# A change to a kernel

A Trainium2 kernel in Tile. Each change is traced through the code before it is run; then its result is given, and at the end why.

## The inputs

The reference program's inputs, by name, type and shape:

~~~text
x: float32 [4, 512, 288]
cond_1152: float32 [4, 288]
L0_cond_P: float32 [288, 64]
L0_cond_W: float32 [2016, 288]
L0_cond_b: float32 [2016]
L1_cond_W_qkv: float32 [288, 864]
L1_cond_b_qkv: float32 [864]
L1_cond_W_proj: float32 [288, 288]
L1_cond_b_proj: float32 [288]
L1_cond_W_fc1: float32 [288, 1152]
L1_cond_b_fc1: float32 [1152]
L1_cond_W_fc2: float32 [1152, 288]
L1_cond_b_fc2: float32 [288]
L1_cond_W_ada: float32 [288, 1728]
L1_cond_b_ada: float32 [1728]
L2_cond_w_qkv: float32 [288, 864]
L2_cond_b_qkv: float32 [864]
L2_cond_w_proj: float32 [288, 288]
L2_cond_b_proj: float32 [288]
L2_cond_qn_g: float32 [18]
L2_cond_qn_b: float32 [18]
L2_cond_kn_g: float32 [18]
L2_cond_kn_b: float32 [18]
L2_cond_w1: float32 [288, 1152]
L2_cond_b1: float32 [1152]
L2_cond_w2: float32 [1152, 288]
L2_cond_b2: float32 [288]
L2_cond_w_ada: float32 [288, 1728]
L2_cond_b_ada: float32 [1728]
L3_cond_w_adaln: float32 [288, 1728]
L3_cond_b_adaln: float32 [1728]
L3_cond_w_qkv: float32 [288, 864]
L3_cond_b_qkv: float32 [864]
L3_cond_w_proj: float32 [288, 288]
L3_cond_b_proj: float32 [288]
L3_cond_w_gate: float32 [288, 4]
L3_cond_w1: float32 [4, 288, 1152]
L3_cond_b1: float32 [4, 1152]
L3_cond_w2: float32 [4, 1152, 288]
L3_cond_b2: float32 [4, 288]
~~~

## The kernel

This version passes the check below. Parts that the changes do not touch are left out, as marked.

~~~python
import itertools
from contextlib import ExitStack
import concourse.bass as bass
import concourse.tile as tile
from concourse import mybir
from concourse._compat import with_exitstack
from concourse.masks import make_identity
F32 = mybir.dt.float32
AF = mybir.ActivationFunctionType
ALU = mybir.AluOpType
AX = mybir.AxisListType
PSUM = bass.MemoryType.PSUM
B, T, C = 4, 512, 288
NT = 4
KC, KP = 3, 96
H, HD, HS = 16, 18, 32
NG = 4
FF = 1152
NF = FF // 128
NE = 4
D = 64
NSK = D * (D - 1) // 2
SQUARINGS = 16
ORDER = 10
SCALE = HD ** -0.5
DIAG = 1e-30
@with_exitstack
def cond_seq_kernel(ctx: ExitStack, tc: tile.TileContext, a: dict, out: bass.AP):
    nc = tc.nc
    pinned = [False]
    def pe(ins):
        return tc.keep_in_program_order(ins) if pinned[0] else ins
    def matmul(*args, **kw):
        return pe(nc.tensor.matmul(*args, **kw))
    def transpose(*args):
        return pe(nc.tensor.transpose(*args))
    dma = nc.sync.dma_start
    ctx.enter_context(nc.allow_non_contiguous_dma(reason="small vectors and padded heads"))
    const = ctx.enter_context(tc.tile_pool(name="const", bufs=1))
    wattn = ctx.enter_context(tc.tile_pool(name="wattn", bufs=2))
    wmlp = ctx.enter_context(tc.tile_pool(name="wmlp", bufs=1))
    ps = ctx.enter_context(tc.tile_pool(name="ps", bufs=2, space=PSUM))
    def pmm(name):
        return ps.tile([128, 512], F32, tag="mm", name=name)
    def pbig(name):
        return ps.tile([128, 2, 512], F32, tag="big", name=name)
    def pacc(name):
        return ps.tile([128, 512], F32, tag="acc", name=name)
    def row(v):
        return v.rearrange("(o n) -> o n", o=1)
    P_in = const.tile([KP, KC, D], F32, name="P_in")
    dma(P_in, a["L0_cond_P"].rearrange("(k p) d -> p k d", p=KP))
    cond = const.tile([B, C], F32, name="cond")
    nc.scalar.dma_start(cond, a["cond_1152"])
    x = []
    for b in range(B):
        xb = const.tile([128, NT, C], F32, name=f"x{b}")
        nc.scalar.dma_start(xb, a["x"][b].rearrange("(p j) c -> p j c", j=NT))
        x.append(xb)
    ident = const.tile([128, 128], F32, name="ident")
    make_identity(nc, ident)
    ones = const.tile([1, 128], F32, name="ones")
    nc.gpsimd.memset(ones, 1.0)
    eps6 = const.tile([128, 1], F32, name="eps6")
    nc.gpsimd.memset(eps6, 1e-6)
    eps5 = const.tile([128, 1], F32, name="eps5")
    nc.gpsimd.memset(eps5, 1e-5)
    bcast = const.tile([H, NG, 128], F32, name="bcast")
    nc.gpsimd.memset(bcast, 0.0)
# ... lines 70 to 75 left out
    sumsel = const.tile([128, NG, H], F32, name="sumsel")
# ... lines 77 to 83 left out
    ones18 = const.tile([128, 1], F32, name="ones18")
    nc.vector.tensor_reduce(ones18, sumsel[:, 0, 0:4], AX.X, ALU.add)
    def head_mask(t, width, val):
        nc.gpsimd.memset(t, val)
        for base, mult in ((0, 1), (HD - 1, -1)):
            nc.gpsimd.affine_select(
                out=t, in_=t, compare_op=ALU.is_ge, fill=0.0, base=base,
                pattern=[[-mult * HS, 4], [0, width]], channel_multiplier=mult,
            )
    varsel = const.tile([128, 4, HS], F32, name="varsel")
    head_mask(varsel, HS, 1.0 / HD)
    def feat_tile(pool, name):
        t = pool.tile([KP + 1, KC, T], F32, name=name)
        nc.gpsimd.memset(t[KP:KP + 1, KC - 1, :], 1.0)
        return t
    hT = [feat_tile(const, f"hT{i}") for i in range(2)]
    def kk(k):
        return KP + 1 if k == KC - 1 else KP
    def mm_c(o, lhs, rhs):
        for k in range(KC):
            matmul(o, lhs(k, kk(k)), rhs(k, kk(k)), start=(k == 0), stop=(k == KC - 1))
    WA, WM = [], []
    def load(t, src):
        tc.keep_in_program_order(dma(t, src))
    def load_attn(l, w_qkv, b_qkv, w_proj, b_proj):
        w_qkv, b_qkv, w_proj, b_proj = a[w_qkv], a[b_qkv], a[w_proj], a[b_proj]
        wqk = wattn.tile([KP + 1, KC, 2, H, HS], F32, tag="wqk", name=f"wqk{l}")
        nc.gpsimd.memset(wqk.rearrange("p k s h r -> p (k s h r)"), 0.0)
        nc.gpsimd.memset(wqk[KP:KP + 1, KC - 1, 1, :, HD:HD + 1], 1.0)
        wv = wattn.tile([KP + 1, KC, C], F32, tag="wv", name=f"wv{l}")
        wp = wattn.tile([128, NG, C], F32, tag="wp", name=f"wp{l}")
        nc.gpsimd.memset(wp, 0.0)
        for s in range(2):
            cols = slice(s * C, (s + 1) * C)
            for k in range(KC):
                load(wqk[0:KP, k, s, :, 0:HD],
                     w_qkv[k * KP:(k + 1) * KP, cols].rearrange("p (h d) -> p h d", d=HD))
            load(wqk[KP:KP + 1, KC - 1, s, :, 0:HD], row(b_qkv[cols]).rearrange("o (h d) -> o h d", d=HD))
        load(wv[0:KP], w_qkv[:, 2 * C:3 * C].rearrange("(k p) n -> p k n", p=KP))
        load(wv[KP:KP + 1, KC - 1, :], row(b_qkv[2 * C:3 * C]))
        w4 = w_proj.rearrange("(g h d) n -> h d g n", g=NG, d=HD)
        for h in range(4):
            load(wp[h * HS:h * HS + HD], w4[h])
        load(wp[HD:HD + 1, 0, :], row(b_proj))
        return wqk, wv, wp
    def load_mlp(l, w1, b1, w2, b2=None, pool=None):
        w1, b1, w2 = (a[v] if isinstance(v, str) else v for v in (w1, b1, w2))
        pool = pool or wmlp
        t1 = pool.tile([KP + 1, KC, FF], F32, tag="w1", name=f"w1_{l}")
        load(t1[0:KP], w1.rearrange("(k p) n -> p k n", p=KP))
        load(t1[KP:KP + 1, KC - 1, :], row(b1))
        t2 = pool.tile([128, NF, C], F32, tag="w2", name=f"w2_{l}")
        load(t2, w2.rearrange("(f p) n -> p f n", p=128))
        if b2 is None:
            return t1, t2, None
        t3 = pool.tile([1, C], F32, tag="b2", name=f"b2_{l}")
        load(t3, row(a[b2]))
        return t1, t2, t3
    sc = const.tile([B, C], F32, name="sc")
    nc.scalar.activation(sc, cond, AF.Silu)
    scT = const.tile([KP + 1, KC, B], F32, name="scT")
# ... lines 145 to 148 left out
    nc.vector.tensor_copy(scT[0:KP].rearrange("p k b -> p (k b)"), pt[:KP, :KC * B])
    modT = []
    grow = const.tile([6 * B, C], F32, name="grow")
    def to_featT(dst, b, src, scale=None, bias=None):
        for k in range(KC):
            p = pmm(f"p_t{b}_{k}")
            for j in range(NT):
                transpose(p[:KP, j * 128:(j + 1) * 128], src[j][:, k * KP:(k + 1) * KP], ident)
            if scale is None:
                nc.scalar.copy(dst[0:KP, k, :], p[:KP, :])
            else:
                nc.scalar.activation(dst[0:KP, k, :], p[:KP, :], AF.Identity,
                                     bias=bias[:, k, b:b + 1], scale=scale[:, k, b:b + 1])
            yield
    with tc.tile_pool(name="l0", bufs=1) as l0, tc.tile_pool(name="l0w", bufs=2) as l0w, \
            tc.tile_pool(name="scratch", bufs=1, space=bass.MemoryType.DRAM) as scratch:
        X = l0.tile([D, 2 * D], F32, name="X")
        At = l0.tile([D, C], F32, name="At")
        Wt = l0.tile([D, D], F32, name="Wt")
        pt = pmm("p_G")
        for k in range(KC):
            matmul(pt[:D, :D], P_in[:, k, :], P_in[:, k, :], start=(k == 0), stop=(k == KC - 1))
        nc.vector.scalar_tensor_tensor(X[:, :D], ident[:D, :D], DIAG, pt[:D, :D], ALU.mult, ALU.add)
        nc.vector.tensor_copy(X[:, D:], ident[:D, :D])
        pt = pmm("p_At")
        for k in range(KC):
            transpose(pt[:D, k * KP:(k + 1) * KP], P_in[:, k, :], ident[:KP, :KP])
        nc.vector.tensor_copy(Wt, pt[:D, :D])
        nc.scalar.copy(At, pt[:D, :C])
        minus = l0.tile([D, D], F32, name="minus")
        nc.gpsimd.memset(minus, -1.0)
        nc.gpsimd.affine_select(out=minus, in_=minus, compare_op=ALU.is_gt, fill=0.0, base=0,
                                pattern=[[-1, D]], channel_multiplier=1)
        U = l0.tile([KP, KC, D], F32, name="U")
        QT = l0.tile([D, C], F32, name="QT")
        Fm = l0.tile([D, D], F32, name="Fm")
        Nm = l0.tile([D, D], F32, name="Nm")
        Rh = l0.tile([D, D], F32, name="Rh")
        Hs = l0.tile([D, D], F32, name="Hs")
        def to_all(name, i, src):
            p = pbig(name)[:D, 0, :src.shape[-1]]
            matmul(p, ident[:D, i:i + 1].to_broadcast([D, D]), src, start=True, stop=True)
            return p
        dve = tc.keep_in_program_order
        def gram_step(i):
            bc = to_all(f"g_bc{i}", i, X[:, i:i + D + 1])
            rn = l0w.tile([D, 1], F32, tag="rn", name=f"rn{i}")
            dve(nc.vector.reciprocal(rn, bc[:, 0:1]))
            dve(nc.vector.scalar_tensor_tensor(Fm[:, i:i + 1], X[:, i:i + 1], rn, minus[:, i:i + 1],
                                               ALU.mult, ALU.mult))
            dve(nc.vector.scalar_tensor_tensor(X[:, i + 1:i + D + 1], bc[:, 1:], Fm[:, i:i + 1],
                                               X[:, i + 1:i + D + 1], ALU.mult, ALU.add))
            nc.scalar.activation(Nm[:, i:i + 1], bc[:, 0:1], AF.Sqrt, scale=0.25)
            nc.gpsimd.tensor_mul(Rh[:, i:i + 1], Fm[:, i:i + 1], Nm[:, i:i + 1])
        def sign_step(i):
# ... lines 204 to 208 left out
            st = l0w.tile([D, 4], F32, tag="st", name=f"st{i}")
# ... lines 210 to 215 left out
        def skew_and_exp():
            yield
            WT = l0.tile([KP + 1, KC, NSK + 1], F32, name="WT")
# ... lines 219 to 221 left out
            for g in range(4):
                wr = l0w.tile([126, 4, C], F32, tag="wr", name=f"wr{g}")
# ... lines 224 to 237 left out
            vs = l0.tile([128, 504], F32, name="vs")
            vd = scratch.tile([B, NSK + 8], F32, name="vd")
# ... lines 240 to 244 left out
            up = l0.tile([128, 2, D], F32, name="up")
# ... lines 246 to 264 left out
            S = l0.tile([128, 4, D], F32, name="S")
# ... lines 266 to 269 left out
            yield
            def products(name, left, right):
                p = pacc(name)
                for m in range(4):
                    for h in range(2):
                        r = slice(h * D, (h + 1) * D)
                        matmul(p[r, m * D:(m + 1) * D], left[r, (m + 2) % 4, :], right[r, m, :],
                                         start=True, stop=True)
                return p[:, :4 * D]
            E = S
            for n in range(ORDER, 1, -1):
                p = products(f"p_ser{n}", S, E)
                yield
                E = l0w.tile([128, 4, D], F32, tag="E", name=f"ser{n}")
# ... lines 284 to 286 left out
            for n in range(SQUARINGS):
                p = products(f"p_sq{n}", E, E)
                yield
                E2 = l0w.tile([128, 4, D], F32, tag="E", name=f"sq{n}")
                dve(nc.vector.scalar_tensor_tensor(E2.rearrange("i m j -> i (m j)"), E.rearrange("i m j -> i (m j)"),
                                                   2.0, p, ALU.mult, ALU.add))
                E = E2
                yield
            Eb = l0.tile([D, B, D], F32, name="Eb")
# ... lines 296 to 298 left out
        def modulations():
            md = l0.tile([128, C], F32, name="md")
            nc.gpsimd.memset(md, 0.0)
            was = {}
            def load(n):
                w, bias = (("L1_cond_W_ada", "L1_cond_b_ada"), ("L2_cond_w_ada", "L2_cond_b_ada"),
                           ("L3_cond_w_adaln", "L3_cond_b_adaln"))[n // 2]
                wa = was[n] = l0w.tile([KP + 1, KC, 3 * C], F32, tag="wa", name=f"wa{n}", bufs=2)
                cols = slice(n % 2 * 3 * C, (n % 2 + 1) * 3 * C)
                nc.scalar.dma_start(wa[0:KP], a[w][:, cols].rearrange("(k p) n -> p k n", p=KP))
                nc.scalar.dma_start(wa[KP:KP + 1, KC - 1, :], row(a[bias][cols]))
# ... lines 310 to 312 left out
            for n in range(6):
                l, half = divmod(n, 2)
                if half == 0:
                    mt = const.tile([KP, 4, KC, B], F32, name=f"modT{l}")
                    gr = l0w.tile([B, 2, C], F32, tag="gr", name=f"gr{l}", bufs=1)
# ... lines 318 to 340 left out
        def featT():
            for b in range(B):
                t = l0.tile([KP, KC, T], F32, name=f"xT{b}")
                xT.append(t)
                for _ in to_featT(t, b, [x[b][:, j, :] for j in range(NT)]):
                    yield
# ... lines 347 to 359 left out
        for _ in main:
            pass
        for _ in side:
            pass
        E = Rm[0]
        dg = l0.tile([D, 4], F32, name="dg")
        norm, rnorm, sign4 = (dg[:, n:n + 1] for n in range(3))
        junk = l0.tile([D, D], F32, name="junk")
        nc.vector.scalar_tensor_tensor(junk, Nm, 2.0, ident[:D, :D], ALU.mult, ALU.mult, accum_out=norm)
        nc.vector.reciprocal(rnorm, norm)
        pt = pmm("p_E")
        transpose(pt[:D, :D], X[:, D:], ident[:D, :D])
        Em = l0.tile([D, D], F32, name="Em")
        nc.scalar.copy(Em, pt[:D, :D])
        pt = pmm("p_Q")
        matmul(pt[:D, :C], Em, At, start=True, stop=True)
        nc.vector.tensor_scalar_mul(QT, pt[:D, :C], rnorm)
        pt = pmm("p_U")
        for k in range(KC):
            transpose(pt[:KP, k * D:(k + 1) * D], QT[:, k * KP:(k + 1) * KP], ident[:D, :D])
        nc.scalar.copy(U.rearrange("p k d -> p (k d)"), pt[:KP, :KC * D])
        z = []
        for b in range(B):
# ... lines 383 to 385 left out
            t = l0.tile([D, T], F32, name=f"z{b}")
            nc.scalar.copy(t, p[:D, :])
            z.append(t)
        nc.vector.scalar_tensor_tensor(junk, Hs, 4.0, ident[:D, :D], ALU.mult, ALU.mult, accum_out=sign4)
        Es = l0.tile([D, B, D], F32, name="Es")
        nc.vector.scalar_tensor_tensor(Es, E, sign4,
                                       Hs.rearrange("p (o d) -> p o d", o=1).to_broadcast([D, B, D]),
                                       ALU.mult, ALU.mult)
        for b in range(B):
            p = pmm(f"p_RU{b}")
            matmul(p[:D, :C], Es[:, b, :], QT, start=True, stop=True)
            t = l0w.tile([D, C], F32, tag="RU", name=f"RU{b}")
            nc.scalar.copy(t, p[:D, :C])
            for j in range(NT):
                p = pmm(f"p_xr{b}_{j}")
                matmul(p[:, :C], z[b][:, j * 128:(j + 1) * 128], t, start=True, stop=True)
                nc.vector.tensor_add(x[b][:, j, :], p[:, :C], x[b][:, j, :])
    NB, LOOK = 3 * B, 10
    work = ctx.enter_context(tc.tile_pool(name="work", bufs=2))
    def stats_of(l, part, b):
        mv = work.tile([128, NT, 2], F32, tag="mv", name=f"mv{l}_{part}_{b}")
        for j in range(NT):
            s6 = work.tile([128, 6], F32, tag="s6", name=f"s6_{l}_{part}_{b}_{j}", bufs=4)
            nc.vector.bn_stats(s6, x[b][:, j, :])
            nc.vector.bn_aggr(mv[:, j, :], s6)
            if j % 2:
                yield 0.4
        r = work.tile([128, 2, NT], F32, tag="rstd", name=f"rstd{l}_{part}_{b}")
        y, t, var = r[:, 0, :], r[:, 1, :], mv[:, :, 1]
        nc.scalar.activation(y, var, AF.Ln, bias=eps6)
        nc.scalar.activation(y, y, AF.Exp, scale=-0.5)
        yield 0.6
        nc.vector.scalar_tensor_tensor(t, var, 1e-6, y, ALU.add, ALU.mult)
        nc.vector.tensor_mul(t, t, y)
        nc.vector.tensor_scalar(t, t, -0.5, 1.5, ALU.mult, ALU.add)
        nc.vector.tensor_mul(y, y, t)
        yield 0.4
        LN[l, part, b] = mv, y
    LN = {}
    def layernorm(l, part, b, dst):
        yield from stats_of(l, part, b)
        mv, rstd = LN.pop((l, part, b))
        xn = []
        for j in range(NT):
            t = work.tile([128, C], F32, tag="xn", name=f"xn{l}_{part}_{b}_{j}", bufs=4)
            nc.vector.tensor_scalar(t, x[b][:, j, :], mv[:, j, 0:1], rstd[:, j:j + 1], ALU.subtract, ALU.mult)
            xn.append(t)
            if j % 2:
                yield 0.4
        for _ in to_featT(dst, b, xn, modT[l][:, 2 * part + 1], modT[l][:, 2 * part]):
            yield 0.7
    def gate(l, part, b):
        p = pmm(f"p_gate{l}_{part}_{b}")
        r = (2 * l + part) * B + b
        matmul(p[:, :C], ident[:6 * B, r:r + 1].to_broadcast([6 * B, 128]), grow, start=True, stop=True)
        t = work.tile([128, C], F32, tag="gate", name=f"gate{l}_{part}_{b}")
        nc.scalar.copy(t, p[:, :C])
        return t
    def add_gated(l, part, b, j, src, g):
        t = work.tile([128, C], F32, tag="gated", name=f"gated{l}_{part}_{b}_{j}", bufs=3)
        nc.vector.tensor_mul(t, src, g)
        nc.gpsimd.tensor_add(x[b][:, j, :], x[b][:, j, :], t)
    def hidden(pool, tag, bufs, l, b, h, w1, func):
        gs = []
        for f0 in range(0, NF, 2):
            fs = range(f0, min(f0 + 2, NF))
            p = pbig(f"p_h{l}_{b}_{f0}")
            for n, f in enumerate(fs):
                mm_c(p[:, n, :], lambda k, m: w1[0:m, k, f * 128:(f + 1) * 128], lambda k, m: h[0:m, k, :])
            t = pool.tile([128, 2, T], F32, tag=tag, name=f"hid{l}_{b}_{f0}", bufs=bufs)
            nc.scalar.activation(t[:, :len(fs), :], p[:, :len(fs), :], func)
            gs += [t[:, n, :] for n in range(len(fs))]
        return gs
    def mlp_out(l, b, j, gs, w2, b2):
        p = pmm(f"p_y{l}_{b}_{j}")
        for f in range(NF):
            matmul(p[:, :C], gs[f][:, j * 128:(j + 1) * 128], w2[:, f, :], start=(f == 0),
                             stop=(b2 is None and f == NF - 1))
        if b2 is not None:
            matmul(p[:, :C], ones, b2, start=False, stop=True)
        return p[:, :C]
    def preload():
        tc.keep_in_program_order(nc.scalar.preload_act_table_set("natural_log_exp_and_others"))
    def expert(e, pool=None):
        return load_mlp(f"e{e}", a["L3_cond_w1"][e], a["L3_cond_b1"][e], a["L3_cond_w2"][e], pool=pool)
    with tc.tile_pool(name="attn", bufs=2) as at:
        p4 = at.tile([128, 4], F32, name="p4", bufs=1)
        nc.gpsimd.memset(p4, 0.0)
        for n, name in enumerate(("L2_cond_qn_g", "L2_cond_qn_b", "L2_cond_kn_g", "L2_cond_kn_b")):
            for h in range(4):
                load(p4[h * HS:h * HS + HD, n:n + 1], a[name].rearrange("(d o) -> d o", o=1))
        nc.gpsimd.tensor_scalar_mul(p4[:, 0:2], p4[:, 0:2], SCALE)
        nc.gpsimd.tensor_add(p4[:, 3:4], p4[:, 3:4], ones18)
        V, M = [], []
        for i in range(2):
            t = at.tile([128, NT, H, HS], F32, name=f"V{i}", tag=f"V{i}", bufs=1)
            nc.gpsimd.memset(t.rearrange("p j h r -> p (j h r)"), 0.0)
            nc.gpsimd.memset(t[:, :, :, HD:HD + 1], 1.0)
            V.append(t)
            t = at.tile([128, NT, 4, HS], F32, name=f"M{i}", tag=f"M{i}", bufs=1)
            nc.gpsimd.memset(t, 0.0)
            M.append(t)
        Q = [[None] * NG for _ in range(NB)]
        K = [[None] * NG for _ in range(NB)]
        O = [[] for _ in range(NB)]
        H2 = {}
        def center_heads(wqk):
            w = wqk.rearrange("p k s h r -> p (k s h) r")[:, :, 0:HD]
            m = work.tile([KP + 1, KC * 2 * H, 1], F32, tag="wmean", name="wmean", bufs=1)
            nc.vector.tensor_reduce(m, w, AX.X, ALU.add)
            nc.gpsimd.tensor_scalar_mul(m, m, -1.0 / HD)
            nc.gpsimd.tensor_add(w, w, m.to_broadcast([KP + 1, KC * 2 * H, HD]))
        def project(n):
            l, b = divmod(n, B)
            wqk, wv, _ = WA[l]
            h = hT[n % 2]
            yield from layernorm(l, 0, b, h)
            def qk_tile(s, g):
                p = pmm(f"p_qk{n}_{s}_{g}")
                for k in range(KC):
                    m = kk(k)
                    matmul(p, wqk[0:m, k, s, 4 * g:4 * g + 4, :].rearrange("p h r -> p (h r)"),
                                     h[0:m, k, :], start=(k == 0), stop=(k == KC - 1))
                    if k < KC - 1:
                        yield 0.86
                t = at.tile([128, T], F32, tag=f"qk{s}", name=f"qk{n}_{s}_{g}", bufs=6)
                (Q, K)[s][n][g] = t
                if l != 1:
                    if s == 0:
                        nc.scalar.activation(t, p, AF.Copy, scale=SCALE)
                    else:
                        nc.vector.tensor_copy(t, p)
                    yield 0.86
                    return
                tmp = at.tile([128, 2, T], F32, tag="e", name=f"tmp{n}_{s}_{g}", bufs=6)
                sq, rs = tmp[:, 0, :], tmp[:, 1, :]
                nc.vector.tensor_copy(t, p)
                nc.scalar.activation(sq, p, AF.Square)
                yield 0.86
                p = pmm(f"p_var{n}_{s}_{g}")
                matmul(p, varsel.rearrange("p h r -> p (h r)"), sq, start=True, stop=True)
                nc.scalar.activation(rs, p, AF.Ln, bias=eps5)
                nc.scalar.activation(rs, rs, AF.Exp, scale=-0.5)
                yield 0.86
                nc.vector.scalar_tensor_tensor(t, t, p4[:, 2 * s:2 * s + 1], rs, ALU.mult, ALU.mult)
                nc.gpsimd.tensor_scalar(t, t, p4[:, 2 * s + 1:2 * s + 2], None, ALU.add)
                yield 0.1
            def v_tile(j):
                p = pmm(f"p_v{n}_{j}")
                mm_c(p[:, :C], lambda k, m: h[0:m, k, j * 128:(j + 1) * 128], lambda k, m: wv[0:m, k, :])
                nc.vector.tensor_copy(V[n % 2][:, j, :, 0:HD], p[:, :C].rearrange("p (h d) -> p h d", d=HD))
                yield 1.47
            for g in range(2):
                yield from qk_tile(0, g)
                yield from qk_tile(1, g)
            for j in range(NT):
                yield from v_tile(j)
            for g in range(2, NG):
                yield from qk_tile(0, g)
                yield from qk_tile(1, g)
        def maxima(G, step):
            n, g = divmod(G, NG)
            j, hp = divmod(step, 2)
            p = pbig(f"p_s{G}_{step}")
            for i in range(2):
                r = slice((2 * hp + i) * HS, (2 * hp + i + 1) * HS)
                matmul(p[:, i, :], Q[n][g][r, j * 128:(j + 1) * 128], K[n][g][r, :], start=True, stop=True)
            nc.vector.tensor_reduce(M[G % 2][:, j, 2 * hp:2 * hp + 2, HD:HD + 1], p, AX.X, ALU.max)
        def take_maxima(G):
            n, g = divmod(G, NG)
            p = pmm(f"p_m{G}")
            for j in range(NT):
                transpose(p[:, j * 128:(j + 1) * 128], M[G % 2][:, j].rearrange("p h r -> p (h r)"), ident)
            nc.vector.tensor_sub(Q[n][g], Q[n][g], p)
        def weigh(G, step):
            n, g = divmod(G, NG)
            c, hp = step // 2, 1 - step % 2
            p = pbig(f"p_st{G}_{step}")
            for i in range(2):
                r = slice((2 * hp + i) * HS, (2 * hp + i + 1) * HS)
                matmul(p[:, i, :], K[n][g][r, c * 128:(c + 1) * 128], Q[n][g][r, :], start=True, stop=True)
            e = at.tile([128, 2, T], F32, tag="e", name=f"e{G}_{step}", bufs=6)
            nc.scalar.activation(e, p, AF.Exp)
            return e
        def sum_values(G, po, c, es):
            n, g = divmod(G, NG)
            for h in range(4):
                matmul(po[h * HS:(h + 1) * HS, :], V[n % 2][:, c, 4 * g + h, :], es[1 - h // 2][:, h % 2, :],
                                 start=(c == 0), stop=(c == NT - 1))
        def finish(n):
            l, b = divmod(n, B)
            o = O[n]
            p = pmm(f"p_sum{n}")
            for g in range(NG):
                matmul(p[:H, :], sumsel[:, g, :], o[g], start=(g == 0), stop=(g == NG - 1))
                yield 0.86
            rs = at.tile([H, T], F32, tag="rs", name=f"rs{n}", bufs=1)
            for j in range(NT):
                cols = slice(j * 128, (j + 1) * 128)
                nc.vector.reciprocal(rs[:, cols], p[:H, cols])
                yield 0.5
            for g in range(NG):
                p = pmm(f"p_rsum{n}_{g}")
                matmul(p, bcast[:, g, :], rs, start=True, stop=True)
                nc.vector.tensor_mul(o[g], o[g], p)
                yield 0.86
            gt = gate(l, 0, b)
            yield 0.5
            for j in range(NT):
                p = pmm(f"p_o{n}_{j}")
                for g in range(NG):
                    matmul(p[:, :C], o[g][:, j * 128:(j + 1) * 128], WA[l][2][:, g, :],
                                     start=(g == 0), stop=(g == NG - 1))
                    if g == 1:
                        yield 0.98
                add_gated(l, 0, b, j, p[:, :C], gt)
                yield 0.98
        def end_of(n):
            yield from finish(n)
            l, b = divmod(n, B)
            if l < 2:
                H2[n] = hT[(n + 1) % 2]
                yield from layernorm(l, 1, b, H2[n])
        def mlp(n):
            l, b = divmod(n, B)
            w1, w2, b2 = WM[l]
            gt = gate(l, 1, b)
            gs = hidden(at, "e", 6, l, b, H2.pop(n), w1, (AF.Gelu_apprx_tanh, AF.Gelu)[l])
            preload()
            for j in range(NT):
                add_gated(l, 1, b, j, mlp_out(l, b, j, gs, w2, b2), gt)
        def pull(gen, budget):
            while budget > 0:
                cost = next(gen, None)
                if cost is None:
                    return 0.0
                budget -= cost
            return budget
        def attend(n, fill, total):
            left = 0.0
            per = max(total / (8 * NG), 1.6)
            for g in range(NG):
                G = NG * n + g
                po = pacc(f"p_av{G}")
                es = []
                for step in range(8):
                    ahead, mstep = divmod(8 * G + step + LOOK, 8)
                    if ahead < NG * NB:
                        maxima(ahead, mstep)
                    es.append(weigh(G, step))
                    if step == 8 - 2 and G + 1 < NG * NB:
                        take_maxima(G + 1)
                    left = pull(fill, left + per)
                    if step % 2:
                        sum_values(G, po, step // 2, es[-2:])
                t = at.tile([128, T], F32, tag="o", name=f"o{G}", bufs=5)
                nc.scalar.copy(t, po)
                O[n].append(t)
            pull(fill, 1e9)
        pinned[0] = True
        preload()
        first = project(0)
        pull(first, 16.5)
        for t in range(LOOK):
            maxima(*divmod(t, 8))
            if t == 8:
                take_maxima(0)
            pull(first, 1.7)
        pull(first, 1e9)
        for n in range(NB):
            parts = [end_of(n - 1)] if n else []
            total = (22.2 if n < 2 * B + 1 else 17.5) if n else 0.0
            if n + 1 < NB:
                parts.append(project(n + 1))
                total += 39.2 if (n + 1) // B == 1 else 31.5
            if n == 1 or n == B + 1:
                l = n // B + 1
                WA.append(load_attn(l, *(("L2_cond_w_qkv", "L2_cond_b_qkv", "L2_cond_w_proj", "L2_cond_b_proj"),
                                         ("L3_cond_w_qkv", "L3_cond_b_qkv", "L3_cond_w_proj", "L3_cond_b_proj"))[l - 1]))
                if l == 1:
                    center_heads(WA[1][0])
            attend(n, itertools.chain(*parts), total)
            if 1 <= n <= 2 * B:
                mlp(n - 1)
            if n == B:
                WM.append(load_mlp(1, "L2_cond_w1", "L2_cond_b1", "L2_cond_w2", "L2_cond_b2"))
            if n == 2 * B:
                WM.append(expert(0))
        pull(end_of(NB - 1), 1e9)
        pinned[0] = False
    l, n16 = 2, B * NT
    with tc.tile_pool(name="moe", bufs=1) as pool, tc.tile_pool(name="moe2", bufs=2) as pool2:
        wg = pool.tile([KP, KC, NE], F32, name="wg")
        load(wg, a["L3_cond_w_gate"].rearrange("(k p) e -> p k e", p=KP))
        b2e = pool.tile([NE, C], F32, name="b2e")
        load(b2e, a["L3_cond_b2"])
        hT += [feat_tile(pool, f"hT{i}") for i in range(2, B)]
        for b in range(B):
            for _ in layernorm(l, 1, b, hT[b]):
                pass
        p = pacc("p_logit")
        for b in range(B):
            for j in range(NT):
                n = b * NT + j
                for k in range(KC):
                    matmul(p[:, n * NE:(n + 1) * NE], hT[b][0:KP, k, j * 128:(j + 1) * 128],
                                     wg[:, k, :], start=(k == 0), stop=(k == KC - 1))
        lg = pool.tile([128, n16, NE], F32, name="lg")
        nc.vector.tensor_copy(lg.rearrange("p n e -> p (n e)"), p[:, :n16 * NE])
        mx = pool.tile([128, n16, 1], F32, name="mx")
        nc.vector.tensor_reduce(mx, lg, AX.X, ALU.max)
        ex = pool.tile([128, n16, NE], F32, name="ex")
        nc.vector.tensor_sub(ex, lg, mx.to_broadcast([128, n16, NE]))
        nc.scalar.activation(ex, ex, AF.Exp)
        rank = pool.tile([128, n16, NE], F32, name="rank")
        for e in range(NE):
            nc.gpsimd.memset(rank[:, :, e:e + 1], float(NE - 1 - e))
        cmp = pool.tile([128, n16, 1], F32, name="cmp")
# ... lines 704 to 708 left out
        cw = pool.tile([128, n16, NE], F32, name="cw")
        nc.vector.scalar_tensor_tensor(cw.rearrange("p n e -> p (n e)"), rank.rearrange("p n e -> p (n e)"),
                                       1.5, ex.rearrange("p n e -> p (n e)"), ALU.is_lt, ALU.mult)
        tot = pool.tile([128, n16, 1], F32, name="tot")
        nc.vector.tensor_reduce(tot, cw, AX.X, ALU.add)
        nc.vector.reciprocal(tot, tot)
        nc.vector.tensor_mul(cw, cw, tot.to_broadcast([128, n16, NE]))
        acc = []
        for b in range(B):
            p = pmm(f"p_cw{b}")
            for j in range(NT):
                transpose(p[:NE, j * 128:(j + 1) * 128], cw[:, b * NT + j, :], ident)
            cwT = pool2.tile([NE, T], F32, tag="cwT", name=f"cwT{b}")
            nc.scalar.copy(cwT, p[:NE, :])
            t = pool.tile([128, NT, C], F32, name=f"acc{b}")
# ... lines 724 to 744 left out
_INS = ['x', 'cond_1152', 'L0_cond_P', 'L0_cond_W', 'L0_cond_b',
# ... lines 746 to 752 left out
_OUTS = [((4, 512, 288), 'float32')]
def kernel(**inputs):
# ... lines 755 to 760 left out
    arrays, args = {}, {}
    for name in _INS:
        v = _np.ascontiguousarray(inputs[name])
        arrays[f"in_{name}_dram"] = v
        args[name] = nc.dram_tensor(f"in_{name}_dram", v.shape, _mybir.dt.from_np(v.dtype), kind="ExternalInput").ap()
    outs = []
    for i, (shape, dtype) in enumerate(_OUTS):
        dt = _mybir.dt.from_np(_np.dtype(dtype))
        outs.append(nc.dram_tensor(f"out_{i}_dram", shape, dt, kind="ExternalOutput").ap())
# ... lines 770 to 774 left out
~~~

## The check

Each version is built for the chip and then run in the instruction-level simulator with its race detector on. The run must end, and the outputs must be finite and agree with the reference within bounds. A version can fail by a data race, a semaphore race, a deadlock, NaN or inf, wrong values, a read of memory that it has not written, or a refusal by the build. The simulator fills memory that was never written with NaN and refuses most reads of bytes that still belong to an earlier tile. Tile gives a tile its slot at its first write; tiles of one tag take their slots in the order in which the code first writes them, while other ready work may be reordered; a deadlock over slots is found when the kernel is built.

## Change 1, to the kernel above

~~~diff
--- before.py
+++ after.py
@@ -28,12 +28,17 @@
 def cond_seq_kernel(ctx: ExitStack, tc: tile.TileContext, a: dict, out: bass.AP):
     nc = tc.nc
     pinned = [False]
-    def pe(ins):
-        return tc.keep_in_program_order(ins) if pinned[0] else ins
-    def matmul(*args, **kw):
-        return pe(nc.tensor.matmul(*args, **kw))
-    def transpose(*args):
-        return pe(nc.tensor.transpose(*args))
+    class InOrder:
+        def __init__(self, engine):
+            self.engine = engine
+        def __getattr__(self, name):
+            f = getattr(self.engine, name)
+            def call(*args, **kw):
+                ins = f(*args, **kw)
+                return tc.keep_in_program_order(ins) if pinned[0] else ins
+            return call
+    vector, scalar = InOrder(nc.vector), InOrder(nc.scalar)
+    matmul, transpose = InOrder(nc.tensor).matmul, InOrder(nc.tensor).transpose
     dma = nc.sync.dma_start
     ctx.enter_context(nc.allow_non_contiguous_dma(reason="small vectors and padded heads"))
     const = ctx.enter_context(tc.tile_pool(name="const", bufs=1))
@@ -155,9 +160,9 @@
             for j in range(NT):
                 transpose(p[:KP, j * 128:(j + 1) * 128], src[j][:, k * KP:(k + 1) * KP], ident)
             if scale is None:
-                nc.scalar.copy(dst[0:KP, k, :], p[:KP, :])
+                scalar.copy(dst[0:KP, k, :], p[:KP, :])
             else:
-                nc.scalar.activation(dst[0:KP, k, :], p[:KP, :], AF.Identity,
+                scalar.activation(dst[0:KP, k, :], p[:KP, :], AF.Identity,
                                      bias=bias[:, k, b:b + 1], scale=scale[:, k, b:b + 1])
             yield
     with tc.tile_pool(name="l0", bufs=1) as l0, tc.tile_pool(name="l0w", bufs=2) as l0w, \
@@ -402,48 +407,46 @@
                 nc.vector.tensor_add(x[b][:, j, :], p[:, :C], x[b][:, j, :])
     NB, LOOK = 3 * B, 10
     work = ctx.enter_context(tc.tile_pool(name="work", bufs=2))
-    def stats_of(l, part, b):
+    def normalize(l, part, b):
+        xn = []
         mv = work.tile([128, NT, 2], F32, tag="mv", name=f"mv{l}_{part}_{b}")
         for j in range(NT):
             s6 = work.tile([128, 6], F32, tag="s6", name=f"s6_{l}_{part}_{b}_{j}", bufs=4)
-            nc.vector.bn_stats(s6, x[b][:, j, :])
-            nc.vector.bn_aggr(mv[:, j, :], s6)
-            if j % 2:
-                yield 0.4
+            vector.bn_stats(s6, x[b][:, j, :])
+            vector.bn_aggr(mv[:, j, :], s6)
+            yield
         r = work.tile([128, 2, NT], F32, tag="rstd", name=f"rstd{l}_{part}_{b}")
         y, t, var = r[:, 0, :], r[:, 1, :], mv[:, :, 1]
-        nc.scalar.activation(y, var, AF.Ln, bias=eps6)
-        nc.scalar.activation(y, y, AF.Exp, scale=-0.5)
-        yield 0.6
-        nc.vector.scalar_tensor_tensor(t, var, 1e-6, y, ALU.add, ALU.mult)
-        nc.vector.tensor_mul(t, t, y)
-        nc.vector.tensor_scalar(t, t, -0.5, 1.5, ALU.mult, ALU.add)
-        nc.vector.tensor_mul(y, y, t)
-        yield 0.4
-        LN[l, part, b] = mv, y
-    LN = {}
-    def layernorm(l, part, b, dst):
-        yield from stats_of(l, part, b)
-        mv, rstd = LN.pop((l, part, b))
-        xn = []
+        scalar.activation(y, var, AF.Ln, bias=eps6)
+        scalar.activation(y, y, AF.Exp, scale=-0.5)
+        yield
+        vector.scalar_tensor_tensor(t, var, 1e-6, y, ALU.add, ALU.mult)
+        vector.tensor_mul(t, t, y)
+        vector.tensor_scalar(t, t, -0.5, 1.5, ALU.mult, ALU.add)
+        vector.tensor_mul(y, y, t)
+        yield
         for j in range(NT):
-            t = work.tile([128, C], F32, tag="xn", name=f"xn{l}_{part}_{b}_{j}", bufs=4)
-            nc.vector.tensor_scalar(t, x[b][:, j, :], mv[:, j, 0:1], rstd[:, j:j + 1], ALU.subtract, ALU.mult)
+            t = work.tile([128, C], F32, tag="xn", name=f"xn{l}_{part}_{b}_{j}", bufs=8)
+            vector.tensor_scalar(t, x[b][:, j, :], mv[:, j, 0:1], y[:, j:j + 1], ALU.subtract, ALU.mult)
             xn.append(t)
-            if j % 2:
-                yield 0.4
-        for _ in to_featT(dst, b, xn, modT[l][:, 2 * part + 1], modT[l][:, 2 * part]):
-            yield 0.7
+            yield
+        XN[l, part, b] = xn
+    XN = {}
+    def layernorm(l, part, b, dst, norm):
+        for _ in norm:
+            pass
+        for _ in to_featT(dst, b, XN.pop((l, part, b)), modT[l][:, 2 * part + 1], modT[l][:, 2 * part]):
+            yield 0.6
     def gate(l, part, b):
         p = pmm(f"p_gate{l}_{part}_{b}")
         r = (2 * l + part) * B + b
         matmul(p[:, :C], ident[:6 * B, r:r + 1].to_broadcast([6 * B, 128]), grow, start=True, stop=True)
         t = work.tile([128, C], F32, tag="gate", name=f"gate{l}_{part}_{b}")
-        nc.scalar.copy(t, p[:, :C])
+        scalar.copy(t, p[:, :C])
         return t
     def add_gated(l, part, b, j, src, g):
         t = work.tile([128, C], F32, tag="gated", name=f"gated{l}_{part}_{b}_{j}", bufs=3)
-        nc.vector.tensor_mul(t, src, g)
+        vector.tensor_mul(t, src, g)
         nc.gpsimd.tensor_add(x[b][:, j, :], x[b][:, j, :], t)
     def hidden(pool, tag, bufs, l, b, h, w1, func):
         gs = []
@@ -453,7 +456,7 @@
             for n, f in enumerate(fs):
                 mm_c(p[:, n, :], lambda k, m: w1[0:m, k, f * 128:(f + 1) * 128], lambda k, m: h[0:m, k, :])
             t = pool.tile([128, 2, T], F32, tag=tag, name=f"hid{l}_{b}_{f0}", bufs=bufs)
-            nc.scalar.activation(t[:, :len(fs), :], p[:, :len(fs), :], func)
+            scalar.activation(t[:, :len(fs), :], p[:, :len(fs), :], func)
             gs += [t[:, n, :] for n in range(len(fs))]
         return gs
     def mlp_out(l, b, j, gs, w2, b2):
@@ -492,14 +495,14 @@
         def center_heads(wqk):
             w = wqk.rearrange("p k s h r -> p (k s h) r")[:, :, 0:HD]
             m = work.tile([KP + 1, KC * 2 * H, 1], F32, tag="wmean", name="wmean", bufs=1)
-            nc.vector.tensor_reduce(m, w, AX.X, ALU.add)
+            vector.tensor_reduce(m, w, AX.X, ALU.add)
             nc.gpsimd.tensor_scalar_mul(m, m, -1.0 / HD)
             nc.gpsimd.tensor_add(w, w, m.to_broadcast([KP + 1, KC * 2 * H, HD]))
-        def project(n):
+        def project(n, norm):
             l, b = divmod(n, B)
             wqk, wv, _ = WA[l]
             h = hT[n % 2]
-            yield from layernorm(l, 0, b, h)
+            yield from layernorm(l, 0, b, h, norm)
             def qk_tile(s, g):
                 p = pmm(f"p_qk{n}_{s}_{g}")
                 for k in range(KC):
@@ -512,34 +515,35 @@
                 (Q, K)[s][n][g] = t
                 if l != 1:
                     if s == 0:
-                        nc.scalar.activation(t, p, AF.Copy, scale=SCALE)
+                        scalar.activation(t, p, AF.Copy, scale=SCALE)
                     else:
-                        nc.vector.tensor_copy(t, p)
+                        vector.tensor_copy(t, p)
                     yield 0.86
                     return
                 tmp = at.tile([128, 2, T], F32, tag="e", name=f"tmp{n}_{s}_{g}", bufs=6)
                 sq, rs = tmp[:, 0, :], tmp[:, 1, :]
-                nc.vector.tensor_copy(t, p)
-                nc.scalar.activation(sq, p, AF.Square)
+                vector.tensor_copy(t, p)
+                scalar.activation(sq, p, AF.Square)
                 yield 0.86
                 p = pmm(f"p_var{n}_{s}_{g}")
                 matmul(p, varsel.rearrange("p h r -> p (h r)"), sq, start=True, stop=True)
-                nc.scalar.activation(rs, p, AF.Ln, bias=eps5)
-                nc.scalar.activation(rs, rs, AF.Exp, scale=-0.5)
+                scalar.activation(rs, p, AF.Ln, bias=eps5)
+                scalar.activation(rs, rs, AF.Exp, scale=-0.5)
                 yield 0.86
-                nc.vector.scalar_tensor_tensor(t, t, p4[:, 2 * s:2 * s + 1], rs, ALU.mult, ALU.mult)
+                vector.scalar_tensor_tensor(t, t, p4[:, 2 * s:2 * s + 1], rs, ALU.mult, ALU.mult)
                 nc.gpsimd.tensor_scalar(t, t, p4[:, 2 * s + 1:2 * s + 2], None, ALU.add)
                 yield 0.1
             def v_tile(j):
                 p = pmm(f"p_v{n}_{j}")
                 mm_c(p[:, :C], lambda k, m: h[0:m, k, j * 128:(j + 1) * 128], lambda k, m: wv[0:m, k, :])
-                nc.vector.tensor_copy(V[n % 2][:, j, :, 0:HD], p[:, :C].rearrange("p (h d) -> p h d", d=HD))
+                vector.tensor_copy(V[n % 2][:, j, :, 0:HD], p[:, :C].rearrange("p (h d) -> p h d", d=HD))
                 yield 1.47
             for g in range(2):
                 yield from qk_tile(0, g)
                 yield from qk_tile(1, g)
             for j in range(NT):
                 yield from v_tile(j)
+            yield None
             for g in range(2, NG):
                 yield from qk_tile(0, g)
                 yield from qk_tile(1, g)
@@ -550,13 +554,13 @@
             for i in range(2):
                 r = slice((2 * hp + i) * HS, (2 * hp + i + 1) * HS)
                 matmul(p[:, i, :], Q[n][g][r, j * 128:(j + 1) * 128], K[n][g][r, :], start=True, stop=True)
-            nc.vector.tensor_reduce(M[G % 2][:, j, 2 * hp:2 * hp + 2, HD:HD + 1], p, AX.X, ALU.max)
+            vector.tensor_reduce(M[G % 2][:, j, 2 * hp:2 * hp + 2, HD:HD + 1], p, AX.X, ALU.max)
         def take_maxima(G):
             n, g = divmod(G, NG)
             p = pmm(f"p_m{G}")
             for j in range(NT):
                 transpose(p[:, j * 128:(j + 1) * 128], M[G % 2][:, j].rearrange("p h r -> p (h r)"), ident)
-            nc.vector.tensor_sub(Q[n][g], Q[n][g], p)
+            vector.tensor_sub(Q[n][g], Q[n][g], p)
         def weigh(G, step):
             n, g = divmod(G, NG)
             c, hp = step // 2, 1 - step % 2
@@ -565,7 +569,7 @@
                 r = slice((2 * hp + i) * HS, (2 * hp + i + 1) * HS)
                 matmul(p[:, i, :], K[n][g][r, c * 128:(c + 1) * 128], Q[n][g][r, :], start=True, stop=True)
             e = at.tile([128, 2, T], F32, tag="e", name=f"e{G}_{step}", bufs=6)
-            nc.scalar.activation(e, p, AF.Exp)
+            scalar.activation(e, p, AF.Exp)
             return e
         def sum_values(G, po, c, es):
             n, g = divmod(G, NG)
@@ -582,12 +586,12 @@
             rs = at.tile([H, T], F32, tag="rs", name=f"rs{n}", bufs=1)
             for j in range(NT):
                 cols = slice(j * 128, (j + 1) * 128)
-                nc.vector.reciprocal(rs[:, cols], p[:H, cols])
-                yield 0.5
+                vector.reciprocal(rs[:, cols], p[:H, cols])
+                yield 0.8
             for g in range(NG):
                 p = pmm(f"p_rsum{n}_{g}")
                 matmul(p, bcast[:, g, :], rs, start=True, stop=True)
-                nc.vector.tensor_mul(o[g], o[g], p)
+                vector.tensor_mul(o[g], o[g], p)
                 yield 0.86
             gt = gate(l, 0, b)
             yield 0.5
@@ -600,12 +604,6 @@
                         yield 0.98
                 add_gated(l, 0, b, j, p[:, :C], gt)
                 yield 0.98
-        def end_of(n):
-            yield from finish(n)
-            l, b = divmod(n, B)
-            if l < 2:
-                H2[n] = hT[(n + 1) % 2]
-                yield from layernorm(l, 1, b, H2[n])
         def mlp(n):
             l, b = divmod(n, B)
             w1, w2, b2 = WM[l]
@@ -614,64 +612,97 @@
             preload()
             for j in range(NT):
                 add_gated(l, 1, b, j, mlp_out(l, b, j, gs, w2, b2), gt)
-        def pull(gen, budget):
-            while budget > 0:
-                cost = next(gen, None)
+        def attend(n, fill, total, norms):
+            left = 0.0
+            for step in range(8 * NG):
+                g, s = divmod(step, 8)
+                G = NG * n + g
+                ahead, mstep = divmod(8 * G + s + LOOK, 8)
+                if ahead < NG * NB:
+                    while Q[ahead // NG][ahead % NG] is None or K[ahead // NG][ahead % NG] is None:
+                        next(fill)
+                    maxima(ahead, mstep)
+                E.append(weigh(G, s))
+                if s == 8 - 2 and G + 1 < NG * NB:
+                    take_maxima(G + 1)
+                if s % 2 == 0:
+                    give_values()
+                left += total / (8 * NG) + (0.5 if s % 2 else -0.5)
+                next(norms, None)
+                while left > 0:
+                    cost = next(fill, None)
+                    if cost is None:
+                        break
+                    left -= cost
+                if s % 2:
+                    ready.append((G, s // 2))
+            for _ in fill:
+                pass
+            for _ in norms:
+                pass
+        def give_values():
+            if not ready:
+                return
+            G, c = ready.pop()
+            if c == 0:
+                PO[0] = pacc(f"p_av{G}")
+            sum_values(G, PO[0], c, E[:2])
+            del E[:2]
+            if c == NT - 1:
+                t = at.tile([128, T], F32, tag="o", name=f"o{G}", bufs=8)
+                scalar.copy(t, PO[0])
+                O[G // NG].append(t)
+        def until_none(gen):
+            for cost in gen:
                 if cost is None:
-                    return 0.0
-                budget -= cost
-            return budget
-        def attend(n, fill, total):
-            left = 0.0
-            per = max(total / (8 * NG), 1.6)
-            for g in range(NG):
-                G = NG * n + g
-                po = pacc(f"p_av{G}")
-                es = []
-                for step in range(8):
-                    ahead, mstep = divmod(8 * G + step + LOOK, 8)
-                    if ahead < NG * NB:
-                        maxima(ahead, mstep)
-                    es.append(weigh(G, step))
-                    if step == 8 - 2 and G + 1 < NG * NB:
-                        take_maxima(G + 1)
-                    left = pull(fill, left + per)
-                    if step % 2:
-                        sum_values(G, po, step // 2, es[-2:])
-                t = at.tile([128, T], F32, tag="o", name=f"o{G}", bufs=5)
-                nc.scalar.copy(t, po)
-                O[n].append(t)
-            pull(fill, 1e9)
+                    return
+                yield cost
+        E, ready, PO = [], [], [None]
         pinned[0] = True
         preload()
-        first = project(0)
-        pull(first, 16.5)
+        P = [project(0, normalize(0, 0, 0))]
         for t in range(LOOK):
+            while Q[0][t // 8] is None or K[0][t // 8] is None:
+                next(P[0])
             maxima(*divmod(t, 8))
             if t == 8:
                 take_maxima(0)
-            pull(first, 1.7)
-        pull(first, 1e9)
+            next(P[0], None)
         for n in range(NB):
-            parts = [end_of(n - 1)] if n else []
-            total = (22.2 if n < 2 * B + 1 else 17.5) if n else 0.0
+            l, b = divmod(n, B)
+            last = n and divmod(n - 1, B)
+            fill, norms, total = [P[n]], [], 10.3
             if n + 1 < NB:
-                parts.append(project(n + 1))
-                total += 39.2 if (n + 1) // B == 1 else 31.5
+                norms.append(normalize(*((n + 1) // B, 0, (n + 1) % B)))
+            if n:
+                fill.append(finish(n - 1))
+                total += 16.0
+            if n + 1 < NB:
+                P.append(project(n + 1, norms[0]))
+                fill.append(until_none(P[n + 1]))
+                total += 18.0 + (3.9 if (n + 1) // B == 1 else 0.0)
+            if n and last[0] < 2:
+                norms.append(normalize(last[0], 1, last[1]))
+                H2[n - 1] = hT[n % 2]
+                fill.append(layernorm(last[0], 1, last[1], H2[n - 1], norms[-1]))
+                total += 1.8
+            if l == 1:
+                total += 3.9
             if n == 1 or n == B + 1:
-                l = n // B + 1
-                WA.append(load_attn(l, *(("L2_cond_w_qkv", "L2_cond_b_qkv", "L2_cond_w_proj", "L2_cond_b_proj"),
-                                         ("L3_cond_w_qkv", "L3_cond_b_qkv", "L3_cond_w_proj", "L3_cond_b_proj"))[l - 1]))
-                if l == 1:
+                WA.append(load_attn(l + 1, *(("L2_cond_w_qkv", "L2_cond_b_qkv", "L2_cond_w_proj", "L2_cond_b_proj"),
+                                             ("L3_cond_w_qkv", "L3_cond_b_qkv", "L3_cond_w_proj", "L3_cond_b_proj"))[l]))
+                if l == 0:
                     center_heads(WA[1][0])
-            attend(n, itertools.chain(*parts), total)
+            attend(n, itertools.chain(*fill), total, itertools.chain(*norms))
             if 1 <= n <= 2 * B:
                 mlp(n - 1)
             if n == B:
                 WM.append(load_mlp(1, "L2_cond_w1", "L2_cond_b1", "L2_cond_w2", "L2_cond_b2"))
             if n == 2 * B:
                 WM.append(expert(0))
-        pull(end_of(NB - 1), 1e9)
+        give_values()
+        for _ in finish(NB - 1):
+            pass
         pinned[0] = False
     l, n16 = 2, B * NT
     with tc.tile_pool(name="moe", bufs=1) as pool, tc.tile_pool(name="moe2", bufs=2) as pool2:
@@ -681,7 +712,7 @@
         load(b2e, a["L3_cond_b2"])
         hT += [feat_tile(pool, f"hT{i}") for i in range(2, B)]
         for b in range(B):
-            for _ in layernorm(l, 1, b, hT[b]):
+            for _ in layernorm(l, 1, b, hT[b], normalize(l, 1, b)):
                 pass
         p = pacc("p_logit")
         for b in range(B):
~~~

### Trace

1. Hunks, in order.
 - `InOrder` wraps tensor, vector and scalar. While `pinned[0]` is true, each instruction issued through `matmul`, `transpose`, `vector` or `scalar` is kept in program order.
 - `to_featT`: its ACT copies become pinned.
 - `stats_of` is replaced by `normalize`. Tag `xn` goes from 4 to 8 slots, results go into `XN`, and `layernorm` takes `norm`.
 - `gate`, `add_gated`, `hidden`, `center_heads`, `qk_tile`, `v_tile`, `maxima`, `take_maxima`, `weigh` and `finish` use the wrappers. `project` takes `norm` and yields `None` after its V tiles.
 - `end_of` and `pull` go.
 - `attend` is rewritten: value sums are delayed through `E`, `ready` and `PO`. Tag `o` goes from 5 to 8 slots.
 - The main loop splits each projection over two `attend` calls, and `norms` is a second chain.
 - The moe loop passes `normalize(l, 1, b)`.

2. Do the wrappers change operands? `call` forwards all arguments and returns the instruction. `matmul` is fetched once, but `pinned[0]` is tested inside `call`, so pinning starts at `pinned[0] = True`. Operands stay the same.

3. Does the larger footprint fit during attention? Bytes per partition:
 - Printed const tiles: P_in 768, cond 1152, x 18432, ident and ones 1024, eps 64, bcast 2048, sumsel 256, ones18 32, varsel 512, hT 12288, sc 1152, scT 64, grow 1152, modT 576. Sum 39520.
 - wattn: 2 × (12288 + 3456 + 4608) = 40704. wmlp: 13824 + 10368 + 1152 = 25344.
 - work: 64 + 128 + 64 + 9216 + 2304 + 3456 + 384 = 15616.
 - attn: p4 32, V 16384, M 4096, qk 24576, e 24576, rs 2048, o 16384. Sum 88096.
 - Total 209280. The Trainium skill's SBUF page gives about 208 KiB usable, about 212,800 bytes, so about 3,500 remain. The printed tiles fit; left-out lines could add const tiles and are not guessed at. PSUM is unchanged: 2 + 4 + 2 banks.

4. Does splitting a projection overwrite `hT` or `V` too soon? In `attend(1)`, `fill` is P[1]'s remainder (reads `hT[1]`), `finish(0)`, P[2] to its `None` (writes `hT[0]`), then `layernorm` into `H2[0] = hT[1]`. P[1] is exhausted before `hT[1]` is rewritten. V[0] is rewritten by P[2]. Its last reader, the final sum of n=0, is issued by `give_values()` at step 0, before the first pull from `fill`. Both close by code order.

5. Are Q and K assigned before use? `while Q[ahead // NG][ahead % NG] is None or ...: next(fill)` pulls until the tiles are registered, and the write of each `t` is issued before the next tile. For the two-step `None` yield of P[0], the prologue passes through with `next(P[0], None)`. In `attend`, however, could `fill` hand out a `None` cost? P[n]'s `None` is consumed by `until_none` in the preceding call. For n=0, the prologue takes ten `next` calls plus those needed for Q[0][0], K[0][0], Q[0][1], K[0][1]. One K-assignment needs to resume past two matmul yields: three layernorm yields, then 12 yields over four qk tiles, then four V yields. If the `None` came out in `attend(0)`, `break` merely ends that step's pulling. `left` stays positive and the next step continues. Only scheduling is affected.

6. What do the delayed sums hold? Run `attend(0)`: s=0 gives E=[e0]; `ready` is empty and `give_values` returns. At s=1, E=[e0,e1] and `ready.append((0,0))`. At s=2, E has three, `give_values` sums e0,e1, leaving [e2]. By s=7, E=[e6,e7] and `(G, 3)` is pushed after that step's pulls. The next group's s=0 sums them and copies `PO[0]`. At step 31 the same happens and the loop ends: two tiles of tag `e` are still waiting for their reader, with no `give_values()` after the loop.

7. Question: who uses tag `e` next? For n=1, after `attend(1)` the loop calls `mlp(0)`, which runs `hidden(at, "e", 6, ...)`. NF = 9 and `range(0, NF, 2)` gives f0 = 0, 2, 4, 6, 8, five tiles. All five are read by every `mlp_out` loop over f = 0..8, so none is released before `mlp_out`. Slots: e6 and e7 of G=7 hold two, hid0 to hid3 take four. hid4 needs a seventh, and the tag has six.

8. Can a slot come free? First writes follow code order, so hid4 must wait for e6 or e7 to be released. Their last reader is `sum_values(7, PO[0], 3, E[:2])`, issued in `attend(2)` at step 0. On PE, the `mlp_out` matmuls of `mlp(0)` come earlier in the code, and `matmul` is pinned. The f=8 matmul reads `gs[8]`, which is hid4. So hid4's ACT write waits for `sum_values`; `sum_values` waits behind the f=8 matmul; that matmul waits for hid4. This is a cycle on every schedule. The old `attend` issued `sum_values` inside the same step, so all six slots were free to turn over before `mlp`.

9. Remaining places: `norms`. `normalize` yields 4 + 1 + 1 + 4 = 10 times, so in `attend(1)` the second chain member, `normalize(0, 1, 0)`, starts at step 10. It reads `x[0]` with `bn_stats` in steps 10 to 13. The budget is 46.1/32 = 1.44 a step, about 16 by then. P[1]'s remainder costs 4 × 2.58 = 10.3, and `finish(0)` spends about 10.6 before its output part. `add_gated(0, 0, 0, ...)` is therefore traced after the statistics. Those would use `x[0]` without the attention residual: wrong values, if a run were reached.

10. Ranking. The slot cycle in `mlp(0)` is met when the kernel is built and needs no particular timing. The stale statistics would need a completed run. The forecast is a deadlock over tag `e`, found at build, ahead of wrong values.

Verdict before the run: it deadlocks (chance of passing: 2 in 100).

### Result

The version deadlocked.

~~~text
DeadlockException: Deadlock detected!
Tile wqk2_5683 (needed by I-5684, InstMemset from kernel.py::116) is waiting for a slot of tag 'wqk' of pool 'wattn' (bufs=2); all of that tag's slots are held by wqk0_1341, wqk1_2719.
Tile wp2_5687 (needed by I-5688, InstMemset from kernel.py::120) is waiting for a slot of tag 'wp' of pool 'wattn' (bufs=2); all of that tag's slots are held by wp0_1345, wp1_2723.
Tile w1_1_5676 (needed by I-5677, InstDMACopy from kernel.py::112) is waiting for a slot of tag 'w1' of pool 'wmlp' (bufs=1); all of that tag's slots are held by w1_0_1362.
Tile hid0_0_8_3394 (needed by I-3395, InstActivation from kernel.py::37) is waiting for a slot of tag 'e' of pool 'attn' (bufs=6); all of that tag's slots are held by e7_6_3311, e7_7_3342, hid0_0_0_3361, hid0_0_2_3370, hid0_0_4_3379, hid0_0_6_3388.
If the tiles on a line above must be live at the same time, raise bufs= for their tag or give some of them another tag.
  line 801, in kernel: with _tile.TileContext(nc) as tc:
~~~

## Trying a fix

Steps 7 and 8 found it: `hid0_0_8` needs a seventh slot of tag `e` while `e7_6`, `e7_7` and four `hid0_0_*` tiles hold all six. The patch issues the pending sum before `mlp`; two more 4096-byte slots would exceed step 3's roughly 3,500 bytes. Step 9's statistics are mended too.

~~~diff
--- before.py
+++ after.py
@@ -513,5 +513,4 @@
                         yield 0.86
                 t = at.tile([128, T], F32, tag=f"qk{s}", name=f"qk{n}_{s}_{g}", bufs=6)
-                (Q, K)[s][n][g] = t
                 if l != 1:
                     if s == 0:
@@ -519,4 +518,5 @@
                     else:
                         vector.tensor_copy(t, p)
+                    (Q, K)[s][n][g] = t
                     yield 0.86
                     return
@@ -533,4 +533,5 @@
                 vector.scalar_tensor_tensor(t, t, p4[:, 2 * s:2 * s + 1], rs, ALU.mult, ALU.mult)
                 nc.gpsimd.tensor_scalar(t, t, p4[:, 2 * s + 1:2 * s + 2], None, ALU.add)
+                (Q, K)[s][n][g] = t
                 yield 0.1
             def v_tile(j):
@@ -605,4 +606,5 @@
                 add_gated(l, 0, b, j, p[:, :C], gt)
                 yield 0.98
+            finished.append(n)
         def mlp(n):
             l, b = divmod(n, B)
@@ -658,5 +660,9 @@
                     return
                 yield cost
-        E, ready, PO = [], [], [None]
+        def after_finish(n, norm):
+            while n not in finished:
+                yield
+            yield from norm
+        E, ready, PO, finished = [], [], [None], []
         pinned[0] = True
         preload()
@@ -683,5 +689,5 @@
                 total += 18.0 + (3.9 if (n + 1) // B == 1 else 0.0)
             if n and last[0] < 2:
-                norms.append(normalize(last[0], 1, last[1]))
+                norms.append(after_finish(n - 1, normalize(last[0], 1, last[1])))
                 H2[n - 1] = hT[n % 2]
                 fill.append(layernorm(last[0], 1, last[1], H2[n - 1], norms[-1]))
@@ -696,4 +702,5 @@
             attend(n, itertools.chain(*fill), total, itertools.chain(*norms))
             if 1 <= n <= 2 * B:
+                give_values()
                 mlp(n - 1)
             if n == B:
~~~

With `E` empty, `mlp` needs five of six slots. `after_finish` holds the second statistics until every `add_gated` of `finish` is issued. A hidden fault is closed too: for l = 1, `Q` and `K` were registered before their normalization, so at step 22 of `attend(3)` `maxima` could read an unfinished `K[4][0]`. Registration now follows the last write. No tile grows. The left-out moe lines, with the larger tag `xn`, are the main remaining risk. Chance of passing: 87 in 100.

The patched version passed the check.

The pass confirms the patch, not each hunk; the patched version was not run on a chip. It cures the fault and gives up the late value sum only where `mlp` follows. One more slot, not two, would give `hid0_0_8` its place, but its 4096 bytes would already exceed the roughly 3,500 left. The early read of `K[4][0]` recounts, but touches only a maximum used as a softmax shift, which the division cancels while exp stays in range.

## Why change 1 failed

A slot of a tag comes free only when its tile's last access, here a read, has run. By the check's statement, first writes of one tag follow code order, and the code pins the PE matmuls. A reader left for after `mlp` therefore cannot free a slot that `mlp` needs. Before the change, `attend` issued the last sum itself. The lines on the other tags are likely consequences: readers of the older weights stand behind the blocked `mlp(0)`.

On a chip. The build stops while the instructions are being ordered, so no program exists and nothing reaches a chip.

The trace in hindsight. The forecast was right; steps 6 to 8 decided it. The space totals recount correctly.

Step 5 is false in "the prologue passes through with `next(P[0], None)`". The prologue makes 9 + 10 = 19 calls, covering 3 + 12 + 4 yields, so the `None` is the twentieth and comes out in `attend(0)`. The step's own fallback, the `break`, covers that. The step also overlooks that for l = 1 a tile was registered two yields before its normalization was issued.

Step 9's "about 16 by then" is low for the last statistics read: before step 13's pulls it is 13 × 1.44 − 0.5, about 18.2. That is still under the roughly 20.9 spent before output, so the stale-statistics finding stands, though no run showed it. The patched version lacks that fault: `after_finish` waits for `finished.append(n)`, which follows the last `add_gated`.

To carry over. When a change delays a tile's last reader past code that writes new tiles of the same tag, count the tag's slots there. If they run out, check whether the order kept on the reader's engine puts that reader behind an instruction that waits, directly or through other instructions, for a tile without a slot.
